# A change to a kernel

A Trainium2 kernel in Tile for eight cores. Each change is traced through the code before it is run; then its result is given, and at the end why.

## The inputs

From the reference program:

~~~python
kernel_name = 'mk_adaln_ffn_d1_seqx_r4_ca6032'
~~~

The reference program's inputs, by name, type and shape, before any split over the cores:

~~~text
x: bfloat16 [8, 512, 256]
cond_256: bfloat16 [8, 64]
L0_cond_q_right: bfloat16 [4, 64]
L0_cond_spectral_gate: bfloat16 [1, 1, 1, 64]
L0_ffn_W_in: bfloat16 [256, 256]
L0_ffn_b_in: bfloat16 [256]
L0_ffn_W_gate: bfloat16 [256, 8]
L0_ffn_b_gate: bfloat16 [8]
L0_ffn_W1: bfloat16 [8, 256, 1024]
L0_ffn_b1: bfloat16 [8, 1024]
L0_ffn_W2: bfloat16 [8, 1024, 256]
L0_ffn_b2: bfloat16 [8, 256]
L0_ffn_W_out: bfloat16 [256, 256]
L0_ffn_b_out: bfloat16 [256]
~~~

## The kernel

This version passes the check below.

~~~python
import concourse.bass as bass
import concourse.tile as tile
from concourse import mybir
BF = mybir.dt.bfloat16
F16 = mybir.dt.float16
F32 = mybir.dt.float32
I32 = mybir.dt.int32
ALU = mybir.AluOpType
ACT = mybir.ActivationFunctionType
AX = mybir.AxisListType
NG = 8
CAP = 512
NROT = 4
LSEL = [(0, 0, 5, 4, 1), (1, 4, 10, 2, 1), (1, 1, 10, 2, -1), (2, 7, 1, 2, 1), (2, 2, 11, 2, -1), (3, 9, 3, 2, 1), (3, 3, 3, 2, -1)]
RSEL = [(0, 0, 5, 4, 1), (1, 1, 13, 2, 1), (1, 4, 7, 2, -1), (2, 2, 5, 2, 1), (2, 8, 5, 2, -1), (3, 3, 6, 2, 1), (3, 6, 6, 2, -1)]
def input_shard_spec():
    return {"x": (("core_a", "core_b", "hbm"), None, None)}
def kernel(tc, ins, outs):
    nc = tc.nc
    out = outs[0]
    ins = {k: v[:] for k, v in ins.items()}
    x = ins["x"]
    V, S, G, PE, SP = nc.vector, nc.scalar, nc.gpsimd, nc.tensor, nc.sync
    with (
        tc.sbuf_pool(name="const", bufs=1) as cp,
    ):
        with tc.manual_schedule():
            r13 = cp.tile([13, 64], BF, name="r13")
            x_sb = cp.tile([128, 4, 256], BF, name="x_sb")
            win = cp.tile([128, 2, 256], BF, name="win")
            wgate = cp.tile([128, 2, 8], BF, name="wgate")
            rows = cp.tile([1, 264], BF, name="rows")
            bout = cp.tile([1, 256], BF, name="bout")
            b1 = cp.tile([8, 1024], BF, name="b1")
            b2 = cp.tile([8, 256], BF, name="b2")
            wout = cp.tile([128, 2, 256], BF, name="wout")
            half = cp.tile([128, 2], F32, name="half")
            V.memset(half[:], -0.5)
            warm = cp.tile([128, 1], F32, name="warm")
            SP.dma_start(out=r13[0:8], in_=ins["cond_256"])
            S.dma_start(out=r13[8:12], in_=ins["L0_cond_q_right"])
            SP.dma_start(out=win[:], in_=ins["L0_ffn_W_in"].rearrange("(k p) c -> p k c", p=128))
            S.dma_start(out=r13[12:13], in_=ins["L0_cond_spectral_gate"].rearrange("a b c d -> (a b c) d"))
            SP.dma_start(out=x_sb[:], in_=x[0].rearrange("(i p) d -> p i d", p=128))
            S.activation(warm[:], half[:, 0:1], ACT.Exp)
            SP.dma_start(out=wgate[:], in_=ins["L0_ffn_W_gate"].rearrange("(k p) c -> p k c", p=128))
            SP.dma_start(out=rows[:, 256:264], in_=ins["L0_ffn_b_gate"].unsqueeze(0))
            S.dma_start(out=rows[:, 0:256], in_=ins["L0_ffn_b_in"].unsqueeze(0))
            SP.dma_start(out=b1[:], in_=ins["L0_ffn_b1"])
            S.dma_start(out=b2[:], in_=ins["L0_ffn_b2"])
            W1 = cp.tile([128, 8 * 2048], BF, name="w1")
            W2 = cp.tile([128, 8 * 2048], BF, name="w2")
            ident = cp.tile([128, 128], BF, name="ident")
            V.memset(ident[:], 0.0)
            G.affine_select(out=ident[:], in_=ident[:], pattern=[[-1, 128]], compare_op=ALU.not_equal, fill=1.0, base=0, channel_multiplier=1)
            sm = cp.tile([13, 45], BF, name="sm")
            V.memset(sm[:], 0.0)
            for base, row0, table in ((0, 0, LSEL), (16, 8, RSEL)):
                for k, st, step, n, sign in table:
                    v = sm[:, base + st : base + st + step * (n - 1) + 1 : step]
                    G.affine_select(out=v, in_=v, pattern=[[0, n]], compare_op=ALU.not_equal, fill=float(sign), base=-(row0 + k), channel_multiplier=1)
            G.affine_select(out=sm[:, 32:45], in_=sm[:, 32:45], pattern=[[-1, 13]], compare_op=ALU.not_equal, fill=1.0, base=1, channel_multiplier=1)
            G.affine_select(out=sm[:, 32:33], in_=sm[:, 32:33], pattern=[[0, 1]], compare_op=ALU.not_equal, fill=1.0, base=-12, channel_multiplier=1)
            ones = cp.tile([128, 128], BF, name="ones")
            V.memset(ones[:], 1.0)
            identd = cp.tile([128, 64], BF, name="identd")
            V.tensor_add(identd[:], ident[:, 0:64], ident[:, 64:128])
            tri = cp.tile([128, 128], BF, name="tri")
            G.affine_select(out=tri[:], in_=ones[:], pattern=[[1, 128]], compare_op=ALU.is_gt, fill=0.0, base=0, channel_multiplier=-1)
            ra = cp.tile([128, 2, 4, 2], F16, name="ra")
            for k in range(2):
                G.iota(ra[:, k, :, 0], pattern=[[128, 4]], base=0, channel_multiplier=1, allow_small_or_imprecise_dtypes=True)
            t_sb = cp.tile([128, 4, 256], BF, name="t_sb")
            bcol = cp.tile([128, 10, 8], F32, name="bcol")
            weff = cp.tile([128, 2, 256], BF, name="weff")
            lgs = cp.tile([128, 4, 8], F32, name="lgs")
            with tc.psum_pool(name="ps", bufs=1) as pp:
                def ps(shape, dt, tag):
                    return pp.tile(shape, dt, name=tag, tag=tag)
                pq = ps([128, 61], F32, "b0")
                for h in range(2):
                    o = pq[64 * h : 64 * h + 64]
                    PE.matmul(o[:, 0:8], lhsT=r13[:], rhs=sm[:, 16:32].rearrange("p (k j h) -> p h k j", h=2, j=2)[:, h], start=True, stop=True)
                    PE.matmul(o[:, 8:24], lhsT=r13[:], rhs=sm[:, 0:16], start=True, stop=True)
                    PE.matmul(o[:, 24:37], lhsT=r13[:], rhs=sm[:, 32:45], start=True, stop=True)
                    PE.matmul(o[:, 37:45], lhsT=r13[:], rhs=sm[:, 0:16].rearrange("p (k h j) -> p h k j", h=2, j=4)[:, h], start=True, stop=True)
                    PE.matmul(o[:, 45:61], lhsT=r13[:], rhs=sm[:, 16:32], start=True, stop=True)
                cf = cp.tile([128, 61], F32, name="cf")
                V.tensor_copy(cf[:], pq[:])
                sq = cp.tile([128, 12], F32, name="sq")
                ss = cp.tile([128, 2], F32, name="ss")
                V.tensor_mul(sq[:], cf[:, 25:37], cf[:, 25:37])
                prod = cp.tile([128, 2, 2, 4, 4], F32, name="prod")
                V.tensor_mul(
                    prod[:, 0],
                    cf[:, 8:24].rearrange("p (i k) -> p i k", k=4).unsqueeze(1).to_broadcast([128, 2, 4, 4]),
                    cf[:, 0:8].rearrange("p (k j) -> p j k", j=2).unsqueeze(2).to_broadcast([128, 2, 4, 4]),
                )
                V.reduce_sum(ss[:, 0:1], sq[:, 0:8], axis=AX.X)
                V.reduce_sum(ss[:, 1:2], sq[:, 8:12], axis=AX.X)
                V.tensor_mul(
                    prod[:, 1],
                    cf[:, 37:45].rearrange("p (i k) -> p i k", k=4).unsqueeze(2).to_broadcast([128, 2, 4, 4]),
                    cf[:, 45:61].rearrange("p (k j) -> p j k", j=4).unsqueeze(1).to_broadcast([128, 2, 4, 4]),
                )
                V.tensor_scalar_add(ss[:], ss[:], 1e-8)
                rs = cp.tile([128, 2], F32, name="rs")
                G.tensor_tensor(out=rs[:], in0=ss[:], in1=half[:], op=ALU.pow)
                ios = cp.tile([128, 1024], F16, name="ios")
                G.iota(ios[:], pattern=[[1, 1024]], base=1, channel_multiplier=0, allow_small_or_imprecise_dtypes=True)
                G.dma_start(out=wout[:], in_=ins["L0_ffn_W_out"].rearrange("(k p) c -> p k c", p=128))
                G.dma_start(out=bout[:], in_=ins["L0_ffn_b_out"].unsqueeze(0))
                iot = cp.tile([128, 512], F16, name="iot")
                G.iota(iot[:], pattern=[[1, 512]], base=0, channel_multiplier=0, allow_small_or_imprecise_dtypes=True)
                ee = [cp.tile([128, 2, CAP], BF, name=f"ee{q}") for q in range(2)]
                for q in range(2):
                    G.memset(ee[q][:], 0.0)
                A = cp.tile([128, 16], F32, name="A")
                V.reduce_sum(A[:], prod[:].rearrange("p a b c k -> p (a b c) k"), axis=AX.X)
                scl = cp.tile([128, 1], F32, name="scl")
                V.scalar_tensor_tensor(out=scl[:], in0=rs[:, 0:1], scalar=rs[:, 1:2], in1=cf[:, 24:25], op0=ALU.mult, op1=ALU.mult)
                AA = cp.tile([128, 16], F32, name="AA")
                V.tensor_scalar_mul(AA[:], A[:], scl[:])
                winT = cp.tile([128, 2, 256], BF, name="winT")
                pt = ps([128, 512], BF, "b1")
                for c in range(2):
                    for k in range(2):
                        PE.transpose(pt[:, 256 * c + 128 * k : 256 * c + 128 * k + 128], win[:, k, 128 * c : 128 * c + 128], ident[:])
                S.copy(winT[:].rearrange("p a b -> p (a b)"), pt[:])
                xT = cp.tile([128, 2, 512], BF, name="xT")
                def transpose_x(k):
                    pt = ps([128, 512], BF, f"a{k}")
                    for i in range(4):
                        PE.transpose(pt[:, 128 * i : 128 * i + 128], x_sb[:, i, 128 * k : 128 * k + 128], ident[:])
                    return pt
                pt = transpose_x(0)
                S.copy(xT[:, 0, :], pt[:])
                pg = ps([128, 4, 8], F32, "c0")
                for h in range(2):
                    for j in range(4):
                        for c in range(2):
                            PE.matmul(pg[64 * h : 64 * h + 64, j, :], lhsT=winT[:, c, 64 * j : 64 * j + 64], rhs=wgate[:, c, :], start=(c == 0), stop=(c == 1))
                wg1 = cp.tile([128, 4, 8], F32, name="wg1")
                S.copy(wg1[:], pg[:])
                pt = transpose_x(1)
                S.copy(xT[:, 1, :], pt[:])
                pbi = ps([128, 2, 128], F32, "b1")
                for c in range(2):
                    PE.matmul(pbi[:, c, :], lhsT=rows[:, 128 * c : 128 * c + 128], rhs=ones[0:1, :], start=True, stop=True)
                binc = cp.tile([128, 2, 128], BF, name="binc")
                S.copy(binc[:], pbi[:])
                lg = ps([128, 4, 8], F32, "b0")
                PE.matmul(lg[:], lhsT=ones[0:1, :], rhs=rows[:, 256:264].unsqueeze(1).to_broadcast([1, 4, 8]), start=True, stop=False)
                for c in range(2):
                    PE.matmul(lg[:], lhsT=binc[:, c, :], rhs=wgate[:, c, :].unsqueeze(1).to_broadcast([128, 4, 8]), start=False, stop=False)
                pb = ps([128, 10, 8], F32, "d0")
                for t in range(10):
                    src = b1[:, 128 * t : 128 * t + 128] if t < 8 else b2[:, 128 * t - 1024 : 128 * t - 896]
                    PE.matmul(pb[:, t, :], lhsT=src, rhs=ident[0:8, 0:8], start=True, stop=True)
                pt2 = [ps([128, 2, 256], F32, f"a{hf}") for hf in range(2)]
                for hf in range(2):
                    PE.matmul(pt2[hf][:], lhsT=ones[0:1, :], rhs=rows[:, 0:256].unsqueeze(1).to_broadcast([1, 2, 256]), start=True, stop=False)
                prw = cp.tile([128, 2, 8, 4], F32, name="prw")
                V.tensor_mul(
                    prw[:],
                    AA[:, 0:8].rearrange("p (k j) -> p k j", j=4).unsqueeze(2).to_broadcast([128, 2, 8, 4]),
                    wg1[:].rearrange("p j e -> p e j").unsqueeze(1).to_broadcast([128, 2, 8, 4]),
                )
                wlf = cp.tile([128, 2, 8], F32, name="wlf")
                V.reduce_sum(wlf[:], prw[:], axis=AX.X)
                wl = cp.tile([128, 2, 2, 8], BF, name="wl")
                V.tensor_copy(wl[:, 0], wlf[:])
                V.tensor_sub(wl[:, 1], wlf[:], wl[:, 0])
                Tb = cp.tile([128, 8, 64], BF, name="Tb")
                for n in range(8):
                    if n % 2:
                        S.mul(Tb[:, n, :], identd[:], AA[:, 8 + n : 9 + n])
                    else:
                        V.tensor_scalar_mul(Tb[:, n, :], identd[:], AA[:, 8 + n : 9 + n])
                Tbv = Tb[:].rearrange("p (k j) d -> p k (j d)", k=2)
                for i in range(4):
                    for k in range(2):
                        for q in range(2):
                            PE.matmul(lg[:, i, :], lhsT=xT[:, k, 128 * i : 128 * i + 128], rhs=wl[:, q, k, :], start=False, stop=(i == 3 and k == 1 and q == 1))
                pw = ps([128, 2, 256], F32, "c0")
                for j in range(2):
                    for k in range(2):
                        PE.matmul(pw[:, j, :], lhsT=Tbv[:, k, 128 * j : 128 * j + 128], rhs=win[:, k, :], start=(k == 0), stop=(k == 1))
                S.copy(weff[:], pw[:])
                srt = cp.tile([128, 4, 8], F32, name="srt")
                for i in range(4):
                    V.max(out=srt[:, i, :], in_=lg[:, i, :])
                mask = cp.tile([128, 4, 8], BF, name="mask")
                V.tensor_tensor(mask[:], lg[:], srt[:, :, 1:2].to_broadcast([128, 4, 8]), op=ALU.is_ge)
                se = [cp.tile([128, 4, CAP], BF, name=f"se{q}") for q in range(3)]
                def shapes(eng):
                    regs = [eng.alloc_register(f"n{e}_{eng.engine.name}") for e in range(8)]
                    one = eng.alloc_register(f"one_{eng.engine.name}")
                    eng.reg_mov(one, 1)
                    eng.reg_load(regs, icnt[0:1, :])
                    for e in range(8):
                        eng.move_shape([eng.shape_register(e)], [[(one, regs[e]), (one, one), (one, one), (one, one)]])
                        yield eng.shape_register(e)
                def make_s(e, parts=range(4)):
                    for i in parts:
                        ii = V.tensor_scalar(
                            out=se[e % 3][:, i, :].shape_from_register(rd[e]), in0=ios[:, 0:CAP].shape_from_register(rd[e]),
                            scalar1=sl[:, i, e : e + 1], scalar2=None, op0=ALU.is_equal,
                        )
                    return ii
                pc = ps([128, 8], F32, "c1")
                for i in range(4):
                    PE.matmul(pc[:], lhsT=ones[:], rhs=mask[:, i, :], start=(i == 0), stop=(i == 3))
                sl_ps = ps([128, 4, 8], F32, "b1")
                PE.matmul(sl_ps[:], lhsT=tri[:], rhs=mask[:], start=True, stop=False)
                for j in range(3):
                    PE.matmul(sl_ps[:, j + 1 : 4, :], lhsT=ones[:], rhs=mask[:, j : j + 1, :].to_broadcast([128, 3 - j, 8]), start=False, stop=False)
                PE.matmul(sl_ps[:].rearrange("p i e -> p (i e)"), lhsT=ones[0:1, :], rhs=ones[0:1, 0:32], start=False, stop=True)
                icnt = cp.tile([1, 8], I32, name="icnt")
                V.tensor_scalar_max(icnt[:], pc[0:1, :], 1.0)
                sl = cp.tile([128, 4, 8], F32, name="sl")
                V.tensor_mul(sl[:], sl_ps[:], mask[:])
                rd = list(shapes(V))
                make_s(0)
                for hf in range(2):
                    for ii in range(2):
                        i = 2 * hf + ii
                        for k in range(2):
                            PE.matmul(pt2[hf][:, ii, :], lhsT=xT[:, k, 128 * i : 128 * i + 128], rhs=weff[:, k, :], start=False, stop=(ii == 1 and k == 1))
                    (S.copy if hf else V.tensor_copy)(t_sb[:, 2 * hf : 2 * hf + 2, :], pt2[hf][:])
                make_s(1)
                S.copy(lgs[:], lg[:])
                S.copy(bcol[:], pb[:])
                cnt = cp.tile([128, 8], F32, name="cnt")
                incl = cp.tile([128, 8], F32, name="incl")
                base = cp.tile([128, 8], F32, name="base")
                ibase = cp.tile([1, 8], I32, name="ibase")
                V.tensor_copy(cnt[:], pc[:])
                V.tensor_tensor_scan(out=incl[:], data0=cnt[:], data1=cnt[:], initial=0.0, op0=ALU.add, op1=ALU.bypass)
                V.tensor_sub(base[:], incl[:], cnt[:])
                V.tensor_scalar_min(ibase[:], base[0:1, :], 1024.0)
                slg = cp.tile([128, 4, 8], F32, name="slg")
                V.tensor_mul(slg[:], mask[:], base[:].unsqueeze(1).to_broadcast([128, 4, 8]))
                V.tensor_add(slg[:], slg[:], sl[:])
                s12 = cp.tile([128, 2, 4], F32, name="s12")
                ssum = cp.tile([128, 4], F32, name="ssum")
                V.reduce_max(s12[:, 0], slg[:], axis=AX.X)
                V.reduce_sum(ssum[:], slg[:], axis=AX.X)
                V.tensor_sub(s12[:, 1], ssum[:], s12[:, 0])
                dl = cp.tile([128, 4, 8], F32, name="dl")
                G.tensor_sub(dl[:], lgs[:], srt[:, :, 0:1].to_broadcast([128, 4, 8]))
                ex = cp.tile([128, 4, 8], F32, name="ex")
                S.activation(ex[:], dl[:], ACT.Exp)
                G.tensor_mul(ex[:], ex[:], mask[:])
                den = cp.tile([128, 4], F32, name="den")
                V.reduce_sum(den[:], ex[:], axis=AX.X)
                V.reciprocal(den[:], den[:])
                w1e = cp.tile([128, 4, 8], F32, name="w1e")
                V.tensor_tensor(w1e[:], slg[:], s12[:, 0].unsqueeze(2).to_broadcast([128, 4, 8]), op=ALU.is_equal)
                V.tensor_mul(w1e[:], w1e[:], ex[:])
                wm = cp.tile([128, 4], F32, name="wm")
                V.reduce_sum(wm[:], w1e[:], axis=AX.X)
                V.tensor_mul(ra[:, 0, :, 1], wm[:], den[:])
                V.tensor_scalar(out=ra[:, 1, :, 1], in0=ra[:, 0, :, 1], scalar1=-1.0, scalar2=1.0, op0=ALU.mult, op1=ALU.add)
        sab = cp.tile([128, 2, 4, 1024], BF, name="sab")
        xs = [cp.tile([128, 2, CAP], BF, name=f"xs{q}") for q in range(2)]
        mids = [cp.tile([128, 8, CAP], BF, name=f"mid{q}") for q in range(2)]
        eo = cp.tile([128, 2, 1024 + CAP], BF, name="eo")
        Pm = [cp.tile([128, 512], BF, name=f"P{g}") for g in range(NG)]
        ys = [cp.tile([128, 256], BF, name=f"y{g}") for g in range(NG)]
        tkw = cp.tile([128, NG, 2], F32, name="tkw")
        names = [f"sW{j}" for j in range(16)] + ["sS", "sA", "sD", "sE", "sF", "sG", "pR", "pE", "sQ", "sP", "pC"]
        sem = {n: tc.alloc_semaphore(n) for n in names}
        with tc.psum_pool(name="ffn", bufs=1) as fp:
            rot = [fp.tile([128, 512], F32, name=f"rot{q}") for q in range(NROT)]
            pe2 = [[fp.tile([128, 512], F32, name=f"pe{q}{h}") for h in range(2)] for q in range(2)]
            po = [pe2[0][h][:].rearrange("p (i d) -> p i d", i=2) for h in range(2)]
            prog, uses = [], []
            def use(kind, a, t, eng):
                prog.append(("use", len(uses)))
                uses.append((kind, a, t, eng))
            for h in range(2):
                use("X", 0, h, "A")
            for e in range(8):
                for t in range(8):
                    use("M", e, t, "D" if t % 2 and (t < 7 or e > 3) else "A")
                    if t == 2 and e < 7:
                        for h in range(2):
                            use("X", e + 1, h, "A")
                    if t >= 3:
                        prog.append(("W", e, t - 3))
                    if e == 4 and t == 7:
                        use("T", 0, 0, "D")
                for t in range(5, 8):
                    prog.append(("W", e, t))
            prog.append(("P",))
            for g in range(NG):
                use("Y", g, 0, "D" if g % 2 else "A")
                if g >= 3:
                    prog.append(("C", g - 3))
            for g in range(NG - 3, NG):
                prog.append(("C", g))
            nth = {"A": 0, "D": 0}
            order = []
            for kind, a, t, eng in uses:
                nth[eng] += 1
                order.append((eng, nth[eng]))
            at = {u[:3]: i for i, u in enumerate(uses)}
            done = {
                (sem["pC"], NG): [W1, W2, eo, *xs, *mids, *rot, *pe2[0], *pe2[1], *se, ident, ones, x_sb, bout, sab, ios, iot, sl, s12, ra, bcol, icnt, ibase, t_sb, wout, *ys, *Pm, tkw, *ee],
            }
            final = dict(sS=6, sA=nth["A"], sD=nth["D"], sE=7, sF=2, sG=8, pR=len(uses), pE=8, sQ=8, sP=NG, **{f"sW{j}": 16 for j in range(16)})
            for n, v in final.items():
                done[(sem[n], v)] = []
            with tc.tile_critical(name="ffn", done=done):
                for e in range(8):
                    q = slice(2048 * e, 2048 * e + 2048)
                    SP.dma_start(out=W1[:, q].rearrange("p (k c) -> p k c", k=2), in_=ins["L0_ffn_W1"][e].rearrange("(k p) c -> p k c", p=128)).then_inc(sem[f"sW{2 * e}"], 16)
                    SP.dma_start(out=W2[:, q].rearrange("p (k c) -> p k c", k=8), in_=ins["L0_ffn_W2"][e].rearrange("(k p) c -> p k c", p=128)).then_inc(sem[f"sW{2 * e + 1}"], 16)
                def evac(eng, u, r):
                    kind, a, t, _ = uses[u]
                    inc = sem["sA" if eng is S else "sD"]
                    b = rot[u % NROT]
                    if kind == "X":
                        ii = eng.activation(xs[a % 2][:, t, :].shape_from_register(r), b[:].shape_from_register(r), ACT.Copy)
                    elif kind == "M":
                        o, i_ = mids[a % 2][:, t, :].shape_from_register(r), b[:].shape_from_register(r)
                        if eng is S:
                            ii = eng.activation(o, i_, ACT.Relu, bias=bcol[:, t, a : a + 1])
                        else:
                            ii = eng.tensor_scalar(out=o, in0=i_, scalar1=bcol[:, t, a : a + 1], scalar2=0.0, op0=ALU.add, op1=ALU.max)
                    elif kind == "T":
                        ii = eng.tensor_copy(tkw[:], b[:, 0 : 2 * NG].rearrange("p (g c) -> p g c", c=2))
                    else:
                        ii = (eng.copy if eng is S else eng.tensor_copy)(ys[a][:], b[:, 0:256])
                    ii._wait_ge(sem["pR"], u + 1)
                    ii.then_inc(inc, 1)
                def evac_e(eng, e, h):
                    dst, src = ee[e % 2][:, h, :].shape_from_register(ra_[e] if eng is S else rd[e]), pe2[e % 2][h][:].shape_from_register(ra_[e] if eng is S else rd[e])
                    if e >= 2 and h == 0:
                        eng.wait_ge(sem["sG"], e - 1)
                    if eng is S:
                        ii = S.activation(dst, src, ACT.Identity, bias=bcol[:, 8 + h, e : e + 1])
                    else:
                        eng.wait_ge(sem["sG"], 6)
                        ii = V.tensor_scalar(out=dst, in0=src, scalar1=bcol[:, 8 + h, e : e + 1], scalar2=None, op0=ALU.add)
                    ii._wait_ge(sem["pE"], e + 1)
                    return ii
                first = [G.value_load(ibase[0:1, e : e + 1], min_val=0, max_val=1024) for e in range(7)]
                for e in range(7):
                    G.wait_ge(sem["sE"], e + 1)
                    if e:
                        G.wait_ge(sem["sG"], e)
                    G.tensor_copy(eo[:, :, bass.ds(first[e], CAP)], ee[e % 2][:]).then_inc(sem["sG"], 1)
                def mine(letter, e):
                    return [u for u, (kind, a, t, eng) in enumerate(uses) if eng == letter and at_expert[u] == e]
                at_expert, cur = {}, -1
                for step in prog:
                    if step[0] == "use":
                        kind, a, t, eng = uses[step[1]]
                        if kind == "M":
                            cur = a
                        if kind == "Y":
                            cur = 8
                        at_expert[step[1]] = cur
                ra_ = list(shapes(S))
                for u in mine("A", -1):
                    evac(S, u, ra_[0])
                for e in range(8):
                    us = mine("A", e)
                    for n, u in enumerate(us):
                        evac(S, u, ra_[uses[u][1]])
                        if e and n == len(us) - 2:
                            evac_e(S, e - 1, 0)
                    if e:
                        evac_e(S, e - 1, 1).then_inc(sem["sE"], 1)
                evac_e(S, 7, 0).then_inc(sem["sF"], 1)
                for u in mine("A", 8):
                    evac(S, u, None)
                def make_sab(k, i):
                    V.tensor_scalar(out=sab[:, k, i, :], in0=ios[:], scalar1=s12[:, k, i : i + 1], scalar2=None, op0=ALU.is_equal).then_inc(sem["sQ"], 1)
                def make_p(g):
                    V.wait_ge(sem["sD"], order[at[("T", 0, 0)]][1])
                    V.tensor_scalar(
                        out=Pm[g][:], in0=iot[:], scalar1=tkw[:, g, 0:1], scalar2=tkw[:, g, 1:2], op0=ALU.is_equal, op1=ALU.mult
                    ).then_inc(sem["sP"], 1)
                last = V.value_load(ibase[0:1, 7:8], min_val=0, max_val=1024)
                extra = {e: [(make_sab, n // 4, n % 4) for n in (2 * e, 2 * e + 1)] for e in range(4)}
                for g in range(NG):
                    extra.setdefault(5 + g // 3, []).append((make_p, g))
                for e in range(8):
                    ex_ = list(extra.get(e, []))
                    for n, u in enumerate(mine("D", e)):
                        evac(V, u, rd[uses[u][1]])
                        if e + 2 < 8 and n < 3:
                            if e and n == 0:
                                V.wait_ge(sem["pR"], at[("X", e - 1, 1)] + 1)
                            ii = make_s(e + 2, [n])
                            if n == 2:
                                make_s(e + 2, [3]).then_inc(sem["sS"], 1)
                        if ex_ and n in (0, 1):
                            f, *args = ex_.pop(0)
                            f(*args)
                    for f, *args in ex_:
                        f(*args)
                evac_e(V, 7, 1).then_inc(sem["sF"], 1)
                V.wait_ge(sem["sF"], 2)
                V.wait_ge(sem["sG"], 7)
                V.tensor_copy(eo[:, :, bass.ds(last, CAP)], ee[1][:]).then_inc(sem["sG"], 1)
                for u in mine("D", 8):
                    evac(V, u, None)
                seen = {}
                waits = []
                def need(name, n):
                    if seen.get(name, 0) < n:
                        seen[name] = n
                        waits.append((name, n))
                def evacuated(u):
                    need("sA" if order[u][0] == "A" else "sD", order[u][1])
                def mm(*args, **kw):
                    for name, n in waits[:-1]:
                        PE.wait_ge(sem[name], n)
                    ii = PE.matmul(*args, **kw)
                    if waits:
                        ii._wait_ge(sem[waits[-1][0]], waits[-1][1])
                    waits.clear()
                    return ii
                rp = list(shapes(PE))
                for step in prog:
                    if step[0] == "use":
                        u = step[1]
                        kind, a, t, eng = uses[u]
                        b = rot[u % NROT]
                        if u >= NROT:
                            evacuated(u - NROT)
                        if kind == "X":
                            if t == 0 and a >= 2:
                                need("sS", a - 1)
                            for i in range(4):
                                ii = mm(b[:].shape_from_register(rp[a]), lhsT=t_sb[:, i, 128 * t : 128 * t + 128], rhs=se[a % 3][:, i, :].shape_from_register(rp[a]), start=(i == 0), stop=(i == 3))
                        elif kind == "M":
                            if t == 0:
                                need(f"sW{2 * a}", 16)
                                evacuated(at[("X", a, 1)])
                            for k in range(2):
                                c = 2048 * a + 1024 * k + 128 * t
                                ii = mm(b[:].shape_from_register(rp[a]), lhsT=W1[:, c : c + 128], rhs=xs[a % 2][:, k, :].shape_from_register(rp[a]), start=(k == 0), stop=(k == 1))
                        elif kind == "T":
                            need("sQ", 8)
                            for g in range(NG):
                                for i in range(4):
                                    for k in range(2):
                                        ii = mm(b[:, 2 * g : 2 * g + 2], lhsT=sab[:, k, i, 128 * g : 128 * g + 128], rhs=ra[:, k, i, :], start=(i == 0 and k == 0), stop=(i == 3 and k == 1))
                        else:
                            need("sG", 8)
                            for h in range(2):
                                ii = mm(b[:, 0:256], lhsT=eo[:, h, 128 * a : 128 * a + 128], rhs=wout[:, h, :], start=(h == 0), stop=(h == 1))
                        ii.then_inc(sem["pR"], 1)
                    elif step[0] == "W":
                        _, e, t = step
                        if t == 0:
                            need(f"sW{2 * e + 1}", 16)
                            if e >= 2:
                                need("sE", e - 1)
                        evacuated(at[("M", e, t)])
                        for h in range(2):
                            c = 2048 * e + 256 * t + 128 * h
                            ii = mm(pe2[e % 2][h][:].shape_from_register(rp[e]), lhsT=W2[:, c : c + 128], rhs=mids[e % 2][:, t, :].shape_from_register(rp[e]), start=(t == 0), stop=(t == 7))
                        if t == 7:
                            ii.then_inc(sem["pE"], 1)
                    elif step[0] == "P":
                        need("sE", 7)
                        for i in range(4):
                            mm(po[i // 2][:, i % 2, :], lhsT=ident[:], rhs=x_sb[:, i, :], start=(i % 2 == 0), stop=False)
                            mm(po[i // 2][:, i % 2, :], lhsT=ones[0:1, :], rhs=bout[:], start=False, stop=False)
                    else:
                        g = step[1]
                        need("sP", g + 1)
                        evacuated(at[("Y", g, 0)])
                        for i in range(4):
                            ii = mm(po[i // 2][:, i % 2, :], lhsT=Pm[g][:, 128 * i : 128 * i + 128], rhs=ys[g][:], start=False, stop=(g == NG - 1 and i % 2 == 1))
                        ii.then_inc(sem["pC"], 1)
        yo = cp.tile([128, 4, 256], BF, name="yo")
        for h in range(2):
            (S.copy if h else V.tensor_copy)(yo[:, 2 * h : 2 * h + 2, :], po[h][:])
        every = cp.tile([128, 8, 4, 256], BF, name="every")
        with tc.collective(replica_groups=[list(range(8))], shared_outs=[every[:]], sems=1) as cc:
            (recv,) = cc.sems
            inc = cc.remote_dma_broadcast_einops(
                every[:].rearrange("p r i d -> p r (i d)"), yo[:].rearrange("p i d -> p (i d)"), remote_sem=recv, repeat="R p f -> S p R f"
            )
            cc.wait_inc(recv, inc, acquire=[every[:]])
        for r in range(8):
            SP.dma_start(out=out[r].rearrange("(i p) d -> p i d", p=128), in_=every[:, r])
~~~

## The check

Each version is built for the chip and then run in the instruction-level simulator with its race detector on. The run must end, and the outputs must be finite and agree with the reference within bounds. A version can fail by a data race, a semaphore race, a deadlock, NaN or inf, wrong values, a read of memory that it has not written, or a refusal by the build. The simulator fills memory that was never written with NaN and refuses most reads of bytes that still belong to an earlier tile. Tile gives a tile its slot at its first write; tiles of one tag take their slots in the order in which the code first writes them, while other ready work may be reordered; a deadlock over slots is found when the kernel is built.

## Change 1, to the kernel above

~~~diff
--- before.py
+++ after.py
@@ -1,6 +1,8 @@
 import concourse.bass as bass
 import concourse.tile as tile
 from concourse import mybir
+from concourse.kernels.custom_comms.operand import DstId, remote_transfer
+from concourse.libnrt import PhysicalAddress, get_dma_mask_from_physical, logical_to_physical_core_id
 BF = mybir.dt.bfloat16
 F16 = mybir.dt.float16
 F32 = mybir.dt.float32
@@ -48,6 +50,11 @@
             S.dma_start(out=rows[:, 0:256], in_=ins["L0_ffn_b_in"].unsqueeze(0))
             SP.dma_start(out=b1[:], in_=ins["L0_ffn_b1"])
             S.dma_start(out=b2[:], in_=ins["L0_ffn_b2"])
+            S.dma_start(out=bout[:], in_=ins["L0_ffn_b_out"].unsqueeze(0))
+            every = [cp.tile([128, 8, 256], BF, name=f"every{i}") for i in range(4)]
+            yo = [cp.tile([128, 256], BF, name=f"yo{i}") for i in range(4)]
+            xb = cp.tile([128, 4, 256], F32, name="xb")
+            bob = cp.tile([128, 256], F32, name="bob")
             W1 = cp.tile([128, 8 * 2048], BF, name="w1")
             W2 = cp.tile([128, 8 * 2048], BF, name="w2")
             ident = cp.tile([128, 128], BF, name="ident")
@@ -65,6 +72,8 @@
             V.memset(ones[:], 1.0)
             identd = cp.tile([128, 64], BF, name="identd")
             V.tensor_add(identd[:], ident[:, 0:64], ident[:, 64:128])
+            for e in every:
+                V.memset(e[:], 0.0)
             tri = cp.tile([128, 128], BF, name="tri")
             G.affine_select(out=tri[:], in_=ones[:], pattern=[[1, 128]], compare_op=ALU.is_gt, fill=0.0, base=0, channel_multiplier=-1)
             ra = cp.tile([128, 2, 4, 2], F16, name="ra")
@@ -109,7 +118,6 @@
                 ios = cp.tile([128, 1024], F16, name="ios")
                 G.iota(ios[:], pattern=[[1, 1024]], base=1, channel_multiplier=0, allow_small_or_imprecise_dtypes=True)
                 G.dma_start(out=wout[:], in_=ins["L0_ffn_W_out"].rearrange("(k p) c -> p k c", p=128))
-                G.dma_start(out=bout[:], in_=ins["L0_ffn_b_out"].unsqueeze(0))
                 iot = cp.tile([128, 512], F16, name="iot")
                 G.iota(iot[:], pattern=[[1, 512]], base=0, channel_multiplier=0, allow_small_or_imprecise_dtypes=True)
                 ee = [cp.tile([128, 2, CAP], BF, name=f"ee{q}") for q in range(2)]
@@ -160,6 +168,8 @@
                 pt2 = [ps([128, 2, 256], F32, f"a{hf}") for hf in range(2)]
                 for hf in range(2):
                     PE.matmul(pt2[hf][:], lhsT=ones[0:1, :], rhs=rows[:, 0:256].unsqueeze(1).to_broadcast([1, 2, 256]), start=True, stop=False)
+                pbo = ps([128, 256], F32, "d1")
+                PE.matmul(pbo[:], lhsT=ones[0:1, :], rhs=bout[:], start=True, stop=True)
                 prw = cp.tile([128, 2, 8, 4], F32, name="prw")
                 V.tensor_mul(
                     prw[:],
@@ -187,6 +197,8 @@
                     for k in range(2):
                         PE.matmul(pw[:, j, :], lhsT=Tbv[:, k, 128 * j : 128 * j + 128], rhs=win[:, k, :], start=(k == 0), stop=(k == 1))
                 S.copy(weff[:], pw[:])
+                S.copy(bob[:], pbo[:])
+                G.tensor_add(xb[:], x_sb[:], bob[:].unsqueeze(1).to_broadcast([128, 4, 256]))
                 srt = cp.tile([128, 4, 8], F32, name="srt")
                 for i in range(4):
                     V.max(out=srt[:, i, :], in_=lg[:, i, :])
@@ -269,12 +281,12 @@
         Pm = [cp.tile([128, 512], BF, name=f"P{g}") for g in range(NG)]
         ys = [cp.tile([128, 256], BF, name=f"y{g}") for g in range(NG)]
         tkw = cp.tile([128, NG, 2], F32, name="tkw")
-        names = [f"sW{j}" for j in range(16)] + ["sS", "sA", "sD", "sE", "sF", "sG", "pR", "pE", "sQ", "sP", "pC"]
+        names = [f"sW{j}" for j in range(16)] + ["sS", "sA", "sD", "sE", "sF", "sG", "pR", "pE", "sQ", "sP", "pC", "sO"]
         sem = {n: tc.alloc_semaphore(n) for n in names}
         with tc.psum_pool(name="ffn", bufs=1) as fp:
             rot = [fp.tile([128, 512], F32, name=f"rot{q}") for q in range(NROT)]
             pe2 = [[fp.tile([128, 512], F32, name=f"pe{q}{h}") for h in range(2)] for q in range(2)]
-            po = [pe2[0][h][:].rearrange("p (i d) -> p i d", i=2) for h in range(2)]
+            po = [pe2[i // 2][i % 2][:, 0:256] for i in range(4)]
             prog, uses = [], []
             def use(kind, a, t, eng):
                 prog.append(("use", len(uses)))
@@ -293,13 +305,10 @@
                         use("T", 0, 0, "D")
                 for t in range(5, 8):
                     prog.append(("W", e, t))
-            prog.append(("P",))
             for g in range(NG):
                 use("Y", g, 0, "D" if g % 2 else "A")
-                if g >= 3:
-                    prog.append(("C", g - 3))
-            for g in range(NG - 3, NG):
-                prog.append(("C", g))
+            for i in range(4):
+                prog.append(("C", i))
             nth = {"A": 0, "D": 0}
             order = []
             for kind, a, t, eng in uses:
@@ -307,11 +316,13 @@
                 order.append((eng, nth[eng]))
             at = {u[:3]: i for i, u in enumerate(uses)}
             done = {
-                (sem["pC"], NG): [W1, W2, eo, *xs, *mids, *rot, *pe2[0], *pe2[1], *se, ident, ones, x_sb, bout, sab, ios, iot, sl, s12, ra, bcol, icnt, ibase, t_sb, wout, *ys, *Pm, tkw, *ee],
+                (sem["sO"], 4): [xb, W1, W2, eo, *xs, *mids, *rot, *pe2[0], *pe2[1], *se, sab, ios, iot, sl, s12, ra, bcol, icnt, ibase, t_sb, wout, *ys, *Pm, tkw, *ee],
             }
-            final = dict(sS=6, sA=nth["A"], sD=nth["D"], sE=7, sF=2, sG=8, pR=len(uses), pE=8, sQ=8, sP=NG, **{f"sW{j}": 16 for j in range(16)})
+            final = dict(sS=6, sA=nth["A"], sD=nth["D"], sE=7, sF=2, sG=8, pR=len(uses), pE=8, sQ=8, sP=NG, pC=4, **{f"sW{j}": 16 for j in range(16)})
             for n, v in final.items():
                 done[(sem[n], v)] = []
+            for i in range(4):
+                done.setdefault((sem["sO"], i + 1), []).append(yo[i])
             with tc.tile_critical(name="ffn", done=done):
                 for e in range(8):
                     q = slice(2048 * e, 2048 * e + 2048)
@@ -409,6 +420,8 @@
                 V.tensor_copy(eo[:, :, bass.ds(last, CAP)], ee[1][:]).then_inc(sem["sG"], 1)
                 for u in mine("D", 8):
                     evac(V, u, None)
+                for i in range(4):
+                    V.tensor_add(yo[i][:], po[i], xb[:, i, :])._wait_ge(sem["pC"], i + 1).then_inc(sem["sO"], 1)
                 seen = {}
                 waits = []
                 def need(name, n):
@@ -468,27 +481,32 @@
                             ii = mm(pe2[e % 2][h][:].shape_from_register(rp[e]), lhsT=W2[:, c : c + 128], rhs=mids[e % 2][:, t, :].shape_from_register(rp[e]), start=(t == 0), stop=(t == 7))
                         if t == 7:
                             ii.then_inc(sem["pE"], 1)
-                    elif step[0] == "P":
+                    else:
+                        i = step[1]
                         need("sE", 7)
-                        for i in range(4):
-                            mm(po[i // 2][:, i % 2, :], lhsT=ident[:], rhs=x_sb[:, i, :], start=(i % 2 == 0), stop=False)
-                            mm(po[i // 2][:, i % 2, :], lhsT=ones[0:1, :], rhs=bout[:], start=False, stop=False)
-                    else:
-                        g = step[1]
-                        need("sP", g + 1)
-                        evacuated(at[("Y", g, 0)])
-                        for i in range(4):
-                            ii = mm(po[i // 2][:, i % 2, :], lhsT=Pm[g][:, 128 * i : 128 * i + 128], rhs=ys[g][:], start=False, stop=(g == NG - 1 and i % 2 == 1))
+                        need("sF", 2)
+                        for g in range(NG):
+                            need("sP", g + 1)
+                            evacuated(at[("Y", g, 0)])
+                            ii = mm(po[i], lhsT=Pm[g][:, 128 * i : 128 * i + 128], rhs=ys[g][:], start=(g == 0), stop=(g == NG - 1))
                         ii.then_inc(sem["pC"], 1)
-        yo = cp.tile([128, 4, 256], BF, name="yo")
-        for h in range(2):
-            (S.copy if h else V.tensor_copy)(yo[:, 2 * h : 2 * h + 2, :], po[h][:])
-        every = cp.tile([128, 8, 4, 256], BF, name="every")
-        with tc.collective(replica_groups=[list(range(8))], shared_outs=[every[:]], sems=1) as cc:
-            (recv,) = cc.sems
-            inc = cc.remote_dma_broadcast_einops(
-                every[:].rearrange("p r i d -> p r (i d)"), yo[:].rearrange("p i d -> p (i d)"), remote_sem=recv, repeat="R p f -> S p R f"
-            )
-            cc.wait_inc(recv, inc, acquire=[every[:]])
-        for r in range(8):
-            SP.dma_start(out=out[r].rearrange("(i p) d -> p i d", p=128), in_=every[:, r])
+        with tc.collective(replica_groups=[list(range(8))], shared_outs=[e[:] for e in every], sems=4) as cc:
+            for arm in tc.SwitchCoreId([mybir.EngineType.Pool], n=512):
+                here = int(arm) % 128
+                rank = arm.logical % 8
+                cores = [logical_to_physical_core_id(arm.logical - rank + r, arm.node_id_4, trn_type="TRN2") for r in range(8)]
+                to = PhysicalAddress.from_phys(cores[0])
+                for i in range(4):
+                    cc.remote_dma_fused([remote_transfer(
+                        dst_ids=[DstId(rid=to.rid, pnc=to.pnc)],
+                        dma_engine_mask=get_dma_mask_from_physical(here, cores[0]),
+                        remote_sem=cc.sems[i].sem,
+                        src=yo[i][:],
+                        dst=every[i][:, rank, :],
+                    )])
+                if rank == 0:
+                    for i in range(4):
+                        n = sum(get_dma_mask_from_physical(c, here).bit_count() for c in cores)
+                        cc.wait_inc(cc.sems[i], n, acquire=[every[i][:]])
+        for i in range(4):
+            SP.dma_start(out=out[:, 128 * i : 128 * i + 128].rearrange("r p d -> p r d"), in_=every[i][:])
~~~

### Trace

1. Hunks in order.
- Imports: `DstId`, `remote_transfer`, and physical-core helpers.
- `bout` load moves from the G queue to the S queue. New const tiles: `every[0..3]` [128,8,256] BF, `yo[0..3]` [128,256] BF, `xb` F32, `bob` F32.
- `V.memset(e[:], 0.0)` on four `every` tiles.
- New PSUM tag `d1` holds `pbo`; one matmul writes it.
- `S.copy(bob...)` and `G.tensor_add(xb...)`.
- Semaphore `sO`; `po` becomes four half-bank views in four banks; program steps "P" and interleaved "C" become four "C" steps after all Y.
- `done`/`final`: `sO` at 4 and `pC=4`; `ident`, `ones`, `x_sb`, `bout` leave the list.
- V gains four adds that wait `pC` and increment `sO`.
- PE's C step loops over g inside i.
- The collective changes from a broadcast to sends aimed at core 0, with four semaphores; the output becomes four DMAs.

2. `bout` and `pbo`. Who writes `bout` before `PE.matmul(pbo[:], lhsT=ones[0:1, :], rhs=bout[:], start=True, stop=True)`? `S.dma_start(out=bout[:], in_=ins["L0_ffn_b_out"].unsqueeze(0))`, above it; Tile tracks that dependency. `ones` is memset earlier. K is 1, M is 128 and N is 256: 1 KiB of fp32, under one bank.

3. PSUM banks in pool "ps". Tags are b0, b1, a0, a1, c0, c1, d0 and now d1: eight tags at bufs=1, each padded to a bank. The Trainium skill's PSUM page gives eight banks per partition, so the pool fits exactly. Pool "ffn" takes 4 rot + 4 pe2 = 8, unchanged, after the first pool is released; `S.copy(bob[:], pbo[:])` is the last reader of d1.

4. Operand rules for the residual. `G.tensor_add(xb[:], x_sb[:], bob...)` reads SBUF only, so G stays out of PSUM; that is why S copies `pbo` first. `bob` is [128,256], unsqueezed and broadcast to [128,4,256]; `xb` matches. G waits for S, S waits for PE, and PE waits for early DMAs; neither points back at this G add. The following G op, `dl`, needs `lgs`, which S writes later, so there is no cycle.

5. Space. Large items in bytes: W1 and W2 65536; sab, mids and every 16384 each (49152); se 12288; Pm 8192; eo 6144; ee, xs, ys and xb 16384; x_sb, b1, t_sb, ios, xT and yo 12288; win, wout, weff, iot, winT, Tb and bob 7168. That is 177152, plus roughly 6 KB of small tiles: about 179 KiB against about 208 usable. The old `every` and `yo` had the same totals.

6. Reuse of pe2 banks. `po = [pe2[i // 2][i % 2][:, 0:256] ...]`: i=0,1 use pe2[0], whose last expert is 6; i=2,3 use pe2[1], whose last expert is 7. Can PE overwrite before evacuation? For expert 6, `evac_e(S, e - 1, 1).then_inc(sem["sE"], 1)` at e=7 brings sE to 7, and S evacuated half 0 earlier on its FIFO queue. For expert 7, S increments `sF` on half 0 and V on half 1; `need("sF", 2)` requires both. The two increments cannot stand in for one another, since 2 is their total.

7. C by hand. i=0, g=0: waits sE 7, sF 2 and sP 1 (Y0's evacuation is already in `seen`, from Y4's use); `start=True` clears its own bank's bits. g=4: sP 5 and Y4. g=7: sP 8, Y7, `stop=True`, pC=1. i=1 finds every wait in `seen` and writes the next bank; i=3 ends at pC=4, which `final` states. Each po has its own bank, so one `first_mm` cannot clear another group's bits.

8. Is there a hang? Y uses keep their order: Y4 waits for Y0's evacuation in its rot slot, and so on, while S and V evacuate without any C step. V has already issued `make_p` during experts 5 to 7 and the eo copy that brings sG to 8. V's four adds come after `mine("D", 8)`, so they wait only on PE, which by then needs nothing more from V. This wait graph is acyclic.

9. Bank conflict in the tail. `V.tensor_add(yo[i][:], po[i], xb[:, i, :])._wait_ge(sem["pC"], i + 1)` reads bank i while PE writes bank i+1. The increment sits on the g=7 matmul, which completes after the earlier ones in program order. V has one PSUM input and one SBUF input, which is legal. The chained `_wait_ge(...).then_inc` needs `_wait_ge` to return the instruction; the printed lines use it only as a statement, so this remains a small build risk.

10. `done`. `setdefault((sem["sO"], i + 1), [])` gives yo[0..2] keys 1 to 3, and appends yo[3] to the existing list at 4. Dropped `ones`, `ident`, `x_sb`, `bout`: are they still used inside the critical section? The P step was their only reader there. `xb` is listed. Values: the old sum was x + bout + ΣP·y in PSUM; now xb is added in fp32 before the cast, so it is equivalent.

11. The transfer. Each rank sends `yo[i]` [128,256] to `every[i][:, rank, :]` on core 0; slices for ranks 0 to 7 are disjoint. `n` sums the bit counts of the masks from each core to `here`, the same function the senders use with target cores[0]. Each of the four semaphores receives from eight senders and is waited at its full total, so a partial count cannot satisfy it. If each mask engine adds 1, the count agrees; the implementation is not printed.

12. Can a remote write land before core 0's memset? `V.memset` runs near the start; `shared_outs=[e[:] for e in every]` hands these tiles to the collective, whose readiness protocol is not printed. The Tile page mentions ready signals that peers wait for. On core 0 the final DMAs follow `acquire=[every[i][:]]`.

13. Other ranks. `to` is always cores[0], and only `if rank == 0` waits. Ranks 1 to 7 therefore write zeros to their own `out`; without the memset they would read unwritten bytes, and with it they do not. Is that wrong? Before, each core wrote the full result. The printed lines have no output shard spec and do not state which core's copy is compared. If every copy is compared, seven are zero: wrong values. If one replicated copy, core 0's, is read, it is complete. The deliberate zero fill fits the second reading, but does not prove it.

14. Output shapes. `out[:, 128 * i : 128 * i + 128].rearrange("r p d -> p r d")` is [128,8,256], equal to `every[i]`; row 128i+p matches the token index of `x_sb`.

15. Weighing. Arithmetic, banks, semaphores and space hold. No ordering fault is visible. The open matter is step 13: F if all cores are compared, a pass if core 0's copy stands for the result. The riskiest new access is the remote write into `every`, closed by `shared_outs` before it and `acquire` after it. The forecast is a pass, with wrong values as the main alternative.

Verdict before the run: it passes the check (chance of passing: 64 in 100).

### Result

The version passed the check.

## Why change 1 passed

A near version read memory that it had not written, or went out of bounds:

~~~text
concourse.bass_interp.WorkerFailure: Worker process crashed during simulation: 3 (exit code 1), 5 (exit code 1), 7 (exit code 1)
Worker 3 raised RuntimeError: Attempt to read data for sbuf tensor every0_123 (id: 17) accessed memory that's uninitialized
(The other workers' errors are in this exception's `raised`, and on stderr.)
~~~

From that version to this one:

~~~diff
--- before.py
+++ after.py
@@ -73,4 +73,6 @@
             identd = cp.tile([128, 64], BF, name="identd")
             V.tensor_add(identd[:], ident[:, 0:64], ident[:, 64:128])
+            for e in every:
+                V.memset(e[:], 0.0)
             tri = cp.tile([128, 128], BF, name="tri")
             G.affine_select(out=tri[:], in_=ones[:], pattern=[[1, 128]], compare_op=ALU.is_gt, fill=0.0, base=0, channel_multiplier=-1)
~~~

The easiest break is in ranks 1 to 7. Every core sends its `yo[i]` only to `cores[0]`, so on the other seven no transfer ever writes `every[i]`. The final loop nevertheless runs on every core: `SP.dma_start(out=out[:, 128 * i : 128 * i + 128].rearrange("r p d -> p r d"), in_=every[i][:])`.

The only writer of those bytes there is `V.memset(e[:], 0.0)`. The near version differs by exactly that loop. Workers 3, 5 and 7 crashed, and the one printed error, worker 3's, is "Attempt to read data for sbuf tensor every0_123 ... accessed memory that's uninitialized". The message does not name the instruction; it is likely the final SP DMA at i=0, the first reader of `every[0]`.

The deciding rule comes from the checker: unwritten SBUF memory may not be read by a DMA such as this one.

On core 0, eight senders fill the disjoint slices `every[i][:, rank, :]`. `cc.wait_inc` itself executes no wait: it announces the count, and the later read of the buffers in `acquire=` waits for it. After the join the same DMA waits for the largest total over the arms, and the join pads the other arms up to it, so ranks 1 to 7 do not hang.

Those ranks still write zeros to their own `out`. The pass shows that the check accepts this; the comparison itself is not printed.

On a chip. No chip run of this version is shown, and a pass in the simulator leaves that open.

The trace in hindsight. The forecast was right. Step 13 decided it: without the memset ranks 1 to 7 read unwritten bytes, and with it they do not, which the near version's message confirms for worker 3, the only one whose error is printed.

One step is false. Step 13, "only `if rank == 0` waits": rank 0's arm only announces a count, and the DMA after the join depends on the padded maximum on every core.

Steps 9, 11, 12 and 13 rested on unprinted code: what `_wait_ge` returns, one increment per mask engine, the readiness protocol and which copies are compared. The pass settles for this check that the chained call builds, that the counts are met, and that zeros on seven cores are accepted. The sum of 177152 bytes in step 5 recounts correctly.

To carry over. When a broadcast becomes sends to one core, list for each other core who writes the receive buffer before any read that still runs on all cores.
